# A change to a kernel

A Trainium2 kernel in Tile for eight cores. Each change is traced through the code before it is run; then its result is given, and at the end why.

## The inputs

From the reference program:

~~~python
kernel_name = 'mk_early_fusion_d1_tok_img1024_r4_38bcdd'
~~~

The reference program's inputs, by name, type and shape, before any split over the cores:

~~~text
x: bfloat16 [64, 3, 84, 84]
txt: bfloat16 [64, 77, 256]
L0_tok_W: bfloat16 [768, 256]
L0_attn_Wq: bfloat16 [256, 256]
L0_attn_Wk: bfloat16 [256, 256]
L0_attn_Wv: bfloat16 [256, 256]
L0_attn_gq: bfloat16 [16]
L0_attn_gk: bfloat16 [16]
L0_attn_Wo: bfloat16 [256, 256]
L0_attn_bo: bfloat16 [256]
L0_attn_ln_w: bfloat16 [256]
L0_attn_ln_b: bfloat16 [256]
L0_ffn_Wg: bfloat16 [256, 8]
L0_ffn_W1: bfloat16 [8, 256, 1024]
L0_ffn_b1: bfloat16 [8, 1024]
L0_ffn_W2: bfloat16 [8, 1024, 256]
L0_ffn_b2: bfloat16 [8, 256]
~~~

## The kernel

This version passes the check below. Parts that the changes do not touch are left out, as marked.

~~~python
import concourse.bass as bass
import concourse.tile as tile
from concourse import mybir
BF = mybir.dt.bfloat16
F16 = mybir.dt.float16
F32 = mybir.dt.float32
I32 = mybir.dt.int32
U32 = mybir.dt.uint32
ALU = mybir.AluOpType
ACT = mybir.ActivationFunctionType
AX = mybir.AxisListType
NB, T, NI, NT, D = 8, 102, 25, 77, 256
E, F, CAP = 8, 1024, 3264
GROUPS = [(0, 2), (2, 5), (5, 8)]
EPS = 1e-5
THRESH, SHARP = 0.29514, 15.0
SL = 128
Q = 4
def input_shard_spec():
    m = ("core_a", "core_b", "hbm")
    return {"x": (m, None, None, None), "txt": (m, None, None)}
def kernel(tc, ins, outs):
    nc = tc.nc
    V, S, G, PE, SP = nc.vector, nc.scalar, nc.gpsimd, nc.tensor, nc.sync
    x, txt, out = ins["x"], ins["txt"], outs[0]
    PSUM = bass.MemoryType.PSUM
    from contextlib import ExitStack
    es = ExitStack()
    with es:
        cp = es.enter_context(tc.tile_pool(name="const", bufs=1))
        wk = es.enter_context(tc.tile_pool(name="work", bufs=2))
        psp = es.enter_context(tc.tile_pool(name="psp", bufs=4, space=PSUM))
        BANKS = {"ps": 4, "av": 2, "yp": 1, "lg": 1}
        def ps(name, shape=(128, 512), dt=F32, tag="ps"):
            return psp.tile(list(shape), dt, name=name, tag=tag, bufs=BANKS[tag])
        def after(later, earlier):
            tc.add_manual_dep(later.ins, earlier.ins.name,
                              mybir.DependencyInfo(mybir.DependencyClass.NoSync, mybir.DependencyReason.DATA),
                              reason="accumulation groups share a bank")
        def behind(later, earlier, why):
            tc.add_manual_dep(later.ins, earlier.ins.name,
                              mybir.DependencyInfo(mybir.DependencyClass.Sync, mybir.DependencyReason.DATA), reason=why)
        ET = mybir.EngineType
        order = tc.manual_schedule(engines={ET.PE, ET.DVE, ET.Activation})
        order.__enter__()
        early = ExitStack()
        pre_p = early.enter_context(tc.tile_pool(name="early", bufs=1))
        xs = pre_p.tile([96, 5, 4, 84], BF, name="xs")
        xq = x[:, :, 0:80, :].rearrange("b c (pi j r) w -> j (b c) pi (r w)", pi=5, j=4)
        for j in range(4):
            (SP if j % 2 == 0 else S).dma_start(out=xs[24 * j:24 * j + 24].rearrange("p pi r w -> p pi (r w)"), in_=xq[j])
        Ht = pre_p.tile([NT, NB, D], BF, name="Ht")
        SP.dma_start(out=Ht[:], in_=txt[:, :, :].rearrange("b t d -> t b d"))
        wraw = {}
        for n in ("Wq", "Wk", "Wv", "Wo"):
            wraw[n] = cp.tile([128, 2, D], BF, name="r" + n)
        sv = cp.tile([128, 128], BF, name="sv")
        V.memset(sv[:], 0.0)
        SP.dma_start(out=sv[0:2, :], in_=ins["L0_attn_ln_w"][:].rearrange("(k p) -> k p", p=128))
        SP.dma_start(out=sv[2:4, :], in_=ins["L0_attn_ln_b"][:].rearrange("(k p) -> k p", p=128))
        ones = cp.tile([128, 128], BF, name="ones")
        G.memset(ones[:], 1.0)
        half = cp.tile([128, 8], F32, name="half")
        V.memset(half[:], -0.5)
        warm = cp.tile([1, 1], F32, name="warm")
        S.activation(warm[:], half[0:1, 0:1], ACT.Gelu)
        ident = cp.tile([128, 128], BF, name="ident")
        G.affine_select(out=ident[:], in_=ones[:], pattern=[[-1, 128]], compare_op=ALU.is_equal, fill=0.0,
                        base=0, channel_multiplier=1)
        for n in ("Wq", "Wk"):
            G.dma_start(out=wraw[n][:], in_=ins["L0_attn_" + n][:, :].rearrange("(k p) d -> p k d", p=128))
        tw = pre_p.tile([128, 6, D], BF, name="tw")
        G.dma_start(out=tw[:], in_=ins["L0_tok_W"][:, :].rearrange("(k p) d -> p k d", p=128))
        H = cp.tile([128, NB, D], F32, name="H")
        bo = cp.tile([128, D], BF, name="bo")
        wg = cp.tile([128, 2, E], BF, name="wg")
        b2 = cp.tile([128, E, D], BF, name="b2")
        W1 = cp.tile([128, E, 2, F], BF, name="W1")
        W2 = cp.tile([128, E, 8, D], BF, name="W2")
        b1r = cp.tile([128, E, 2, 128], BF, name="b1r")
        xp = pre_p.tile([96, 4, 400], BF, name="xp")
        scr = nc.dram_tensor("patch_scr", [600, 256], BF)
        for r in range(4):
            (S.copy if r % 2 == 0 else V.tensor_copy)(
                xp[:, r, :].rearrange("p (pw pi pj) -> p pw pi pj", pi=5, pj=5),
                xs[:, :, r, 0:80].rearrange("p pi (pj pw) -> p pw pi pj", pj=5))
        xst = SP.dma_start(out=scr[:, :].rearrange("r i -> (r i)").rearrange("(q j e) -> j q e", j=4, e=1600),
                           in_=xp[:].rearrange("p r e -> p (r e)"))
        un = pre_p.tile([128, 5, 256], BF, name="un")
        und = SP.dma_start(out=un[:120, :, :], in_=scr[:, :].rearrange("(a p) i -> p a i", p=120))
        upper = cp.tile([128, 128], BF, name="upper")
        hsel = cp.tile([128, 8], BF, name="hsel")
        htmp = cp.tile([128, 8], BF, name="htmp")
        G.affine_select(out=htmp[:], in_=ones[:, :8], pattern=[[-16, 8]], compare_op=ALU.is_ge, fill=0.0,
                        base=0, channel_multiplier=1)
        G.affine_select(out=hsel[:], in_=htmp[:], pattern=[[16, 8]], compare_op=ALU.is_ge, fill=0.0,
                        base=15, channel_multiplier=-1)
        hall = pre_p.tile([32, 4, 128], BF, name="hall")
        hall2 = pre_p.tile([32, 4, 128], BF, name="hall2")
        on4 = ones[:32, :].unsqueeze(1).broadcast_to([32, 4, 128])
        G.affine_select(out=hall[:], in_=on4, pattern=[[128, 4], [1, 128]], compare_op=ALU.is_ge, fill=0.0,
                        base=0, channel_multiplier=-16)
        G.affine_select(out=hall2[:], in_=hall[:], pattern=[[-128, 4], [-1, 128]], compare_op=ALU.is_ge, fill=0.0,
                        base=15, channel_multiplier=16)
        pk = pre_p.tile([32, 2, 16], F32, name="pk")
        G.affine_select(out=pk[:], in_=ones[:32, :32].rearrange("p (j k) -> p j k", j=2), pattern=[[-1, 2], [-2, 16]],
                        compare_op=ALU.is_equal, fill=0.0, base=0, channel_multiplier=1)
        gv2 = cp.tile([2, 128], BF, name="gv2")
        G.dma_start(out=gv2[0:1, :], in_=ins["L0_attn_gq"][:].unsqueeze(0).unsqueeze(0).broadcast_to([1, 8, 16]))
        G.dma_start(out=gv2[1:2, :], in_=ins["L0_attn_gk"][:].unsqueeze(0).unsqueeze(0).broadcast_to([1, 8, 16]))
        cb = cp.tile([128, 1], F32, name="cb")
        G.memset(cb[:], -0.5 * SHARP * THRESH)
        G.affine_select(out=upper[:], in_=ones[:], pattern=[[1, 128]], compare_op=ALU.is_gt, fill=0.0,
                        base=0, channel_multiplier=-1)
        iof = cp.tile([128, 128], F32, name="iof")
        G.iota(iof[:], pattern=[[1, 128]], base=0, channel_multiplier=0, allow_small_or_imprecise_dtypes=True)
        ioe = cp.tile([128, E], F32, name="ioe")
        G.iota(ioe[:], pattern=[[SL, E]], base=0, channel_multiplier=0, allow_small_or_imprecise_dtypes=True)
        io16 = cp.tile([128, 128], F16, name="io16")
        G.tensor_scalar(io16[:], iof[:], -1000.0, 1.0, op0=ALU.add, op1=ALU.mult)
        onf = pre_p.tile([128, T], F32, name="onf")
        G.memset(onf[:], 1.0)
        shf = pre_p.tile([128, T], F32, name="shf")
        G.affine_select(out=shf[:], in_=onf[:], pattern=[[-1, T]], compare_op=ALU.is_equal, fill=0.0,
                        base=NI, channel_multiplier=1)
        shi = pre_p.tile([128, 4, NI], F32, name="shi")
        G.affine_select(out=shi[:], in_=onf[:, :NI].unsqueeze(1).broadcast_to([128, 4, NI]), pattern=[[-32, 4], [-1, NI]],
                        compare_op=ALU.is_equal, fill=0.0, base=0, channel_multiplier=1)
        trif = cp.tile([128, 8, 8], F32, name="trif")
        G.affine_select(out=trif[:], in_=onf[:, :64].rearrange("p (a b) -> p a b", a=8), pattern=[[1, 8], [-1, 8]],
                        compare_op=ALU.is_gt, fill=0.0, base=0, channel_multiplier=0)
        bsel = cp.tile([128, 4, SL], BF, name="bsel")
        G.affine_select(out=bsel[:], in_=ones[:].unsqueeze(1).broadcast_to([128, 4, SL]), pattern=[[-1, 4], [0, SL]],
                        compare_op=ALU.is_equal, fill=0.0, base=0, channel_multiplier=1)
        row0 = cp.tile([128, 128], BF, name="row0")
        G.affine_select(out=row0[:], in_=ones[:], pattern=[[0, 128]], compare_op=ALU.is_equal, fill=0.0,
                        base=0, channel_multiplier=1)
        RW = 3 * T + 128
        ress = [cp.tile([128, RW], F16, name=f"res{j}") for j in range(8)]
        for t_ in ress:
            G.memset(t_[:, 4 * T:], 0.0)
        hl = G.dma_start(out=H[NI:T, :, :], in_=txt[:, :, :].rearrange("b t d -> t b d"))
        rest = [hl] + [SP.dma_start(out=wraw[n][:], in_=ins["L0_attn_" + n][:, :].rearrange("(k p) d -> p k d", p=128))
                       for n in ("Wv", "Wo")] + [
                SP.dma_start(out=bo[:], in_=ins["L0_attn_bo"][:].unsqueeze(0).broadcast_to([128, D])),
# ... lines 146 to 152 left out
        def lnln(mv, rows, nb, tag, res, eng=V):
            ab = wk.tile([128, 2, nb], F32, name="ab", tag=tag + "ab")
# ... lines 155 to 159 left out
            y = wk.tile([128, 2 * nb], F32, name="rs_y", tag=tag + "y")
# ... lines 161 to 163 left out
            else:
                t = wk.tile([128, 2 * nb], F32, name="rs_t", tag=tag + "t")
                ti = wk.tile([128, 2 * nb], I32, name="rs_i", tag=tag + "i")
# ... lines 167 to 177 left out
            sc = wk.tile([128, nb], F32, name="sc", tag=tag + "sc")
# ... lines 179 to 182 left out
            V.tensor_tensor(sc[r], sc[r], y[r, nb:2 * nb], op=ALU.mult)
        def drain(*gens):
            gens = list(gens)
            while gens:
                for g in list(gens):
                    if next(g, "end") == "end":
                        gens.remove(g)
        x1T = cp.tile([128, 2, NB, T], BF, name="x1T")
        qp = cp.tile([128, 2, 2, NB, T], BF, name="qp")
        kk = cp.tile([128, 2, NB, T], BF, name="kk")
        def qkproj(cs, cols, nb, half, t0, w, rawt, sqt, sq):
            for c in cs:
                i, m = c // 2, c % 2
                pt = ps("qk")
                for k in range(2):
                    PE.matmul(pt[:, :cols], lhsT=wqk[:, k, i, 128 * m:128 * m + 128], rhs=x1T[:, k, half:half + nb, t0:t0 + w],
                              start=k == 0, stop=k == 1)
                S.activation(rawt[:, c, :], pt[:, :cols], ACT.Identity, bias=bqk[:, c:c + 1])
                sq.tensor_tensor(sqt[:, c, :], rawt[:, c, :], rawt[:, c, :], op=ALU.mult)
                yield
        def invnorm(ss, rows, n, tag, res):
            y = pre_p.tile([128, n], F32, name="in_y", tag=tag + "y")
            t = pre_p.tile([128, n], F32, name="in_t", tag=tag + "t")
            ti = pre_p.tile([128, n], I32, name="in_i", tag=tag + "i")
            rn = pre_p.tile([128, n], BF, name="rn", tag=tag + "rn")
            r = slice(0, rows)
            res.append(rn)
            V.tensor_scalar(ti[r], ss.bitcast(I32), 1, None, op0=ALU.logical_shift_right)
            yield
            V.tensor_scalar(y[r].bitcast(I32), ti[r], -1, 0x5F1FFFF9, op0=ALU.mult, op1=ALU.add)
            yield
            V.tensor_tensor(t[r], y[r], ss, op=ALU.mult)
            yield
            V.tensor_tensor(t[r], t[r], y[r], op=ALU.mult)
            yield
            V.scalar_tensor_tensor(t[r], t[r], -2.38924456, y[r], op0=ALU.add, op1=ALU.mult)
            yield
            V.tensor_scalar(rn[r], t[r], -0.703952253, 1e12, op0=ALU.mult, op1=ALU.min)
        stt_ = wk.tile([128, NB, 6], F32, name="stt_", tag="stt_")
        mvt = wk.tile([128, NB, 2], F32, name="mvt", tag="mvt")
        sct_ = cp.tile([128, NB], F32, name="sct_")
        rawt = [pre_p.tile([128, 4, Q * NT], BF, name=f"raw{q}") for q in range(2)]
        sqt = [pre_p.tile([128, 4, Q * NT], BF, name=f"sq{q}") for q in range(2)]
        x1p, rnt, lt = {}, [[], []], [[], []]
        def text_stats(q):
            for b in range(Q * q, Q * q + Q):
                V.bn_stats(stt_[:NT, b, :], Ht[:, b, :])
                yield
            for b in range(Q * q, Q * q + Q):
                V.bn_aggr(mvt[:NT, b, :], stt_[:NT, b, :])
                yield
        def text_ln(q, eng):
            return lnln(mvt[:, Q * q:Q * q + Q, :], NT, Q, f"lt{q}", lt[q], eng)
        def text_x1(q):
            V.tensor_copy(sct_[:NT, Q * q:Q * q + Q], lt[q][1][:NT, :])
            x1p[q] = ps("x1p", (128, 2, Q, 128), BF)
            for bb in range(Q):
                b = Q * q + bb
                x1 = wk.tile([128, D], BF, name="x1", tag="x1", bufs=4)
                V.tensor_scalar(x1[:NT], Ht[:, b, :], mvt[:NT, b, 0:1], lt[q][0][:NT, Q + bb:Q + bb + 1], op0=ALU.subtract, op1=ALU.mult)
                for m in range(2):
                    PE.transpose(x1p[q][:, m, bb, :NT], x1[:NT, 128 * m:128 * m + 128], ident[:NT, :NT])
        def text_x1T(q):
            for m in range(2):
                S.copy(x1T[:, m, Q * q:Q * q + Q, NI:T], x1p[q][:, m, :, :NT])
        def text_qk(q, cs, sq):
            return qkproj(cs, Q * NT, Q, Q * q, NI, NT, rawt[q], sqt[q], sq)
        def text_ss(q):
            sst = ps("sst", tag="lg" if q == 0 else "yp")
            for bb in range(Q):
                for c in range(4):
                    o0 = 32 * bb + 8 * c
                    PE.matmul(sst[:NT, o0:o0 + 8], lhsT=sqt[q][:, c, NT * bb:NT * bb + NT], rhs=hsel[:], start=True, stop=True)
            return invnorm(sst[:NT, :128], NT, 128, f"it{q}", rnt[q])
        def text_rnT(q):
            tp = ps("rnp", (128, Q, 256), BF)[:32]
            for bb in range(Q):
                PE.transpose(tp[:, bb, :NT], rnt[q][0][:NT, 32 * bb:32 * bb + 32], ident[:NT, :NT])
            rnT = wk.tile([32, Q, NT], BF, name="rnT", tag="rnT")
            S.copy(rnT[:], tp[:, :, :NT])
            return rnT
        def text_norm(q, rnT, vs):
            for v in vs:
                c = v // 2 if v < 4 else v - 2
                rb = ps("rb")
                PE.matmul(rb[:, :Q * NT], lhsT=hrow[:, v, :], rhs=rnT[:].rearrange("h b t -> h (b t)"), start=True, stop=True)
                o = (qp[:, v // 2, v % 2, :, :] if v < 4 else kk[:, v - 4, :, :])[:, Q * q:Q * q + Q, NI:T]
                if v >= 4:
                    rs_ = wk.tile([128, Q * NT], BF, name="rs_", tag="rs_")
                    S.copy(rs_[:], rb[:, :Q * NT])
                    rb = rs_
                (V if v < 4 else G).tensor_tensor(o, rb[:, :Q * NT].rearrange("p (b t) -> p b t", b=Q),
                                rawt[q][:, c, :].rearrange("p (b t) -> p b t", b=Q), op=ALU.mult)
                yield
        def smalls():
            par = pre_p.tile([32, 2], F32, name="par")
            V.reduce_sum(par[:], pk[:], axis=AX.X)
            yield
            for v in range(6):
                if v < 4:
                    V.tensor_scalar(hrow[:, v, :], hall2[:, v // 2, :], par[:, v % 2:v % 2 + 1], None, op0=ALU.mult)
                else:
                    V.tensor_copy(hrow[:, v, :], hall2[:, v - 2, :])
                yield
            gps = ps("gps", (128, 1024), BF, tag="yp")
            PE.transpose(gps[:, :2], gv2[:, :], ident[:2, :2])
            gT = cp.tile([128, 2], F32, name="gT")
            V.tensor_copy(gT[:], gps[:, :2])
            yield
            for i in range(2):
                for m in range(2):
                    V.tensor_scalar(gsel[:, i, m, 16 * i + 8 * m:16 * i + 8 * m + 8], hsel[:], gT[:, i:i + 1], None, op0=ALU.mult)
                    yield
        hrow = cp.tile([32, 6, 128], BF, name="hrow")
        gsel = cp.tile([128, 2, 2, 32], BF, name="gsel")
        V.memset(gsel[:], 0.0)
        unT = pre_p.tile([128, 2, NB, 96], BF, name="unT")
        V.memset(unT[:, :, :, 75:96], 0.0)
        vps = ps("vps", (128, 1024), BF)
        PE.transpose(vps[:, :4], sv[:4, :], ident[:4, :4])
        vT = cp.tile([128, 4], F32, name="vT")
        S.copy(vT[:], vps[:, :4])
        lnb = cp.tile([128, 2], BF, name="lnb")
        S.copy(lnb[:], vps[:, 2:4])
        wqk = cp.tile([128, 2, 2, D], BF, name="wqk")
        for i, n in enumerate(("Wq", "Wk")):
            for k in range(2):
                S.activation(wqk[:, k, i, :], wraw[n][:, k, :], ACT.Copy, scale=vT[:, k:k + 1])
        bps = ps("bps")
        for i, n in enumerate(("Wq", "Wk")):
            for m in range(2):
                for k in range(2):
                    mi = PE.matmul(bps[:, 2 * i + m:2 * i + m + 1], lhsT=wraw[n][:, k, 128 * m:128 * m + 128],
                                   rhs=lnb[:, k:k + 1], start=k == 0, stop=k == 1)
                    if i + m > 0 and k == 0:
                        after(mi, last)
                    last = mi
        bqk = cp.tile([128, 4], F32, name="bqk")
        S.copy(bqk[:], bps[:, :4])
        sm = smalls()
        drain(text_stats(0))
        drain(text_ln(0, V))
        text_x1(0)
        text_x1T(0)
        drain(text_stats(1))
        ln1 = text_ln(1, G)
        for _ in range(3):
            next(ln1)
        for _ in text_qk(0, range(4), V):
            next(sm)
            next(sm)
        for hf in range(2):
            tp = ps("ups", (128, 1024), BF)
            for a in range(5):
                PE.transpose(tp[:, 120 * a:120 * a + 120], un[:120, a, 128 * hf:128 * hf + 128], ident[:120, :120])
            (V.tensor_copy if hf == 0 else S.copy)(unT[:, hf, :, :75], tp[:, :600].rearrange("p (b u) -> p b u", b=NB))
        in0 = text_ss(0)
        sti = wk.tile([128, 2, 6], F32, name="sti", tag="sti")
        mvi = wk.tile([128, 2, 2], F32, name="mvi", tag="mvi")
        emb = [ps("emb", tag="av") for q in range(2)]
        for q in range(2):
            n = 0
            for j in range(3):
                for hf in range(2):
                    for bb in range(Q):
                        PE.matmul(emb[q][32 * bb:32 * bb + 32, :D], lhsT=unT[:, hf, Q * q + bb, j:96:3], rhs=tw[:, 2 * j + hf, :],
                                  start=n == 0, stop=n == 5)
                    n += 1
        drain(ln1)
        text_x1(1)
        for q in range(2):
            V.bn_stats(sti[:, q, :], emb[q][:, :D])
            V.bn_aggr(mvi[:, q, :], sti[:, q, :])
        li = []
        lni = lnln(mvi, 128, 2, "li", li, G)
        for _ in range(3):
            next(lni)
        text_x1T(1)
        drain(in0)
        rnT0 = text_rnT(0)
        ri, sci = li
        nmi = wk.tile([128, 1], F32, name="nmi", tag="nmi")
        V.scalar_tensor_tensor(nmi[:], mvi[:, 1, 0:1], -1.0, ri[:, 3:4], op0=ALU.mult, op1=ALU.mult)
        for q in range(2):
            x1 = wk.tile([128, D], BF, name="x1i", tag="x1i")
            if q == 0:
                V.tensor_scalar(x1[:], emb[q][:, :D], mvi[:, q, 0:1], ri[:, 2 + q:3 + q], op0=ALU.subtract, op1=ALU.mult)
            else:
                S.activation(x1[:], emb[q][:, :D], ACT.Identity, bias=nmi[:, 0:1], scale=ri[:, 3:4])
            tp = ps("x1ip", (128, 1024), BF, tag="lg" if q == 0 else "yp")
            for m in range(2):
                PE.transpose(tp[:, 128 * m:128 * m + 128], x1[:, 128 * m:128 * m + 128], ident[:])
            (V.tensor_copy if q == 0 else S.copy)(
                x1T[:, :, Q * q:Q * q + Q, 0:NI], tp[:, :256].rearrange("p (m b t) -> p m b t", m=2, b=Q)[:, :, :, :NI])
        drain(text_norm(0, rnT0, (0, 1)), sm)
        rawi = pre_p.tile([128, 4, NB * NI], BF, name="rawi")
        sqi = pre_p.tile([128, 4, NB * NI], BF, name="sqi")
        drain(qkproj(range(4), NB * NI, NB, 0, 0, NI, rawi, sqi, V))
        drain(lni)
        ssi = ps("ssi", tag="lg")
        for q in range(2):
            for c in range(4):
                PE.matmul(ssi[:100, 32 * q + 8 * c:32 * q + 8 * c + 8], lhsT=sqi[:, c, 100 * q:100 * q + 100], rhs=hsel[:],
                          start=True, stop=True)
        rni = []
        drain(invnorm(ssi[:100, :64], 100, 64, "ii", rni))
        rni = rni[0]
        drain(text_norm(0, rnT0, (4, 2, 5, 3)))
        def H_img(bs):
            for b in bs:
                S.copy(H[0:NI, b, :], emb[b // Q][32 * (b % Q):32 * (b % Q) + NI, :D])
        H_img(range(2))
        tp = ps("rnpi", (128, 1024), BF, tag="yp")
        for q in range(2):
            PE.transpose(tp[:32, 100 * q:100 * q + 100], rni[:100, 32 * q:32 * q + 32], ident[:100, :100])
        rnTi = wk.tile([32, 200], BF, name="rnTi", tag="rnTi")
        S.copy(rnTi[:], tp[:32, :200])
        for v in (0, 1, 4, 2, 3, 5):
            c = v // 2 if v < 4 else v - 2
            rb = ps("rbi")
            PE.matmul(rb[:, :NB * NI], lhsT=hrow[:, v, :], rhs=rnTi[:], start=True, stop=True)
            o = (qp[:, v // 2, v % 2, :, :] if v < 4 else kk[:, v - 4, :, :])[:, :, 0:NI]
            V.tensor_tensor(o, rb[:, :NB * NI].rearrange("p (b t) -> p b t", b=NB),
                            rawi[:, c, :].rearrange("p (b t) -> p b t", b=NB), op=ALU.mult)
        sc2 = cp.tile([128, NB, 2], F32, name="sc2")
        G.memset(sc2[:, :, 0], 1.0)
        def v_scale(q):
            sps = ps("sps", tag="yp")
            PE.matmul(sps[:T, 0:Q], lhsT=shf[:NT, :], rhs=sct_[:NT, Q * q:Q * q + Q], start=True, stop=False, skip_group_check=True)
            for bb in range(Q):
                PE.matmul(sps[:NI, bb:bb + 1], lhsT=shi[:, bb, :], rhs=sci[:, q:q + 1],
                          start=False, stop=bb == Q - 1, skip_group_check=True)
            V.tensor_copy(sc2[:T, Q * q:Q * q + Q, 1], sps[:T, :Q])
        v_scale(0)
        H_img(range(2, 8))
        for b_ in (b2, b1r):
            G.memset(b_[:], 0.0)
        SP.dma_start(out=b2[0:1], in_=ins["L0_ffn_b2"][:, :].unsqueeze(0))
        SP.dma_start(out=b1r[0:4], in_=ins["L0_ffn_b1"][:, :].rearrange("e (a f p) -> f e a p", a=2, p=128))
        def text1():
            drain(text_qk(1, (0, 1), G))
            yield
            drain(text_qk(1, (2, 3), G))
            yield
            drain(text_ss(1))
            yield
            rnT = text_rnT(1)
            yield
            drain(text_norm(1, rnT, (4, 0, 1)))
            yield
            drain(text_norm(1, rnT, (5, 2, 3)))
            v_scale(1)
            for b in range(NB):
                G.tensor_tensor(H[:T, b, :], H[:T, b, :], bo[:T, :], op=ALU.add)
        GR = [{"gi": gi, "b0": b0, "nb": b1 - b0} for gi, (b0, b1) in enumerate(GROUPS)]
        state = {}
        cnt = cp.tile([128, 17], F32, name="cnt")
        V.memset(cnt[:], 0.0)
        top = cp.tile([1, 8], F32, name="top")
        V.memset(top[:], 0.0)
        mv2 = cp.tile([128, NB, 2], F32, name="mv2")
        def stage2(b):
            gt = wk.tile([128, 2, 16], F32, name="gt", tag="gt", bufs=3)
            gv = wk.tile([128, D], BF, name="gv", tag="gv", bufs=3)
            vp = ps("vp")
            for k in range(2):
                last = PE.matmul(vp[:T, :D], lhsT=x1T[:, k, b, :], rhs=wraw["Wv"][:, k, :], start=k == 0, stop=k == 1)
            n = 0
            for v in range(6):
                i, m = (0, v // 2) if v < 4 else (1, v - 4)
                mi = PE.matmul(vp[:T, 256:288], lhsT=qp[:, m, v % 2, b, :] if i == 0 else kk[:, m, b, :], rhs=gsel[:, i, m, :],
                               start=v == 0, stop=v == 5)
                if v == 0:
                    after(mi, last)
            V.tensor_tensor(gt[:T], vp[:T, 256:288].rearrange("p (a h) -> p a h", a=2),
                            sc2[:T, b, :].unsqueeze(2).broadcast_to([T, 2, 16]), op=ALU.mult)
            V.tensor_tensor(gv[:T].rearrange("p (h d) -> p h d", d=16), vp[:T, :D].rearrange("p (h d) -> p h d", d=16),
                            gt[:T, 1, :].unsqueeze(2).broadcast_to([T, 16, 16]), op=ALU.mult)
            yield
            for j in range(4):
                sp = ps("sp")
                for m in range(2):
                    PE.matmul(sp[:T, 2 * T * m:2 * T * m + 2 * T], lhsT=kk[32 * j:32 * j + 32, m, b, :],
                              rhs=qp[32 * j:32 * j + 32, m, :, b, :], start=True, stop=True)
                res = ress[4 * (b % 2) + j]
                S.activation(res[:T, :4 * T], sp[:T, :4 * T], ACT.Tanh, bias=cb[:T, 0:1], scale=0.5 * SHARP)
                if j % 2 == 1:
                    yield
            av = ps("av", tag="av")
            PE.matmul(av[:, :D], lhsT=ones[:T, :], rhs=gv[:T, :], start=True, stop=False, skip_group_check=True)
            for j in range(4):
                res = ress[4 * (b % 2) + j]
                for s4 in range(4):
                    h = 8 * (s4 // 2) + 2 * j + s4 % 2
                    mi = PE.matmul(av[:, 16 * h:16 * h + 16], lhsT=res[:T, T * s4:T * s4 + 128], rhs=gv[:T, 16 * h:16 * h + 16],
                                   start=False, stop=(j == 3 and s4 == 3), skip_group_check=True)
            coll = wk.tile([128, D], BF, name="coll", tag="coll")
            V.tensor_tensor(coll[:T].rearrange("p (h d) -> p h d", d=16), av[:T, :D].rearrange("p (h d) -> p h d", d=16),
                            gt[:T, 0, :].unsqueeze(2).broadcast_to([T, 16, 16]), op=ALU.mult)
            yield
            tp = ps("cp", (128, 1024), BF)
            for m in range(2):
                PE.transpose(tp[:, 128 * m:128 * m + T], coll[:T, 128 * m:128 * m + 128], ident[:T, :T])
            cT = wk.tile([128, 2, T], BF, name="cT", tag="cT")
            V.tensor_copy(cT[:], tp[:, :256].rearrange("p (m t) -> p m t", m=2)[:, :, :T])
            yield
            for k in range(2):
                PE.matmul(av[:T, 256:512], lhsT=cT[:, k, :], rhs=wraw["Wo"][:, k, :], start=k == 0, stop=k == 1)
            V.tensor_tensor(H[:T, b, :], H[:T, b, :], av[:T, 256:512], op=ALU.add)
            st2 = wk.tile([128, 6], F32, name="st2", tag="st2")
            V.bn_stats(st2[:T, :], H[:T, b, :])
            V.bn_aggr(mv2[:T, b, :], st2[:T, :])
        acc = cp.tile([128, 24], BF, name="acc")
        V.memset(acc[:], 0.0)
        for gd in GR:
            gd["x2"] = cp.tile([128, gd["nb"], D], BF, name=f"x2_{gd['gi']}")
            G.memset(gd["x2"][96:128], 0.0)
            gd["pm"] = cp.tile([128, gd["nb"], 8], F32, name=f"pm_{gd['gi']}")
            G.memset(gd["pm"][96:128], 0.0)
            gd["n"] = cp.tile([1, 12], I32, name=f"n32_{gd['gi']}")
            for j, c_ in enumerate((1, SL, 4, 2)):
                G.memset(gd["n"][:, 8 + j:9 + j], c_)
        def onehot(gd, ep):
            for e in (2 * ep, 2 * ep + 1):
                for i in range(gd["nb"]):
                    V.tensor_scalar(gd["S"][:, i, e, :], io16[:, :SL], gd["pm"][:, i, e:e + 1], None, op0=ALU.is_equal)
        def stage3(gd):
            gi, b0, nb, x2, pm, n32 = (gd[n] for n in ("gi", "b0", "nb", "x2", "pm", "n"))
            a2 = wk.tile([128, nb], F32, name="a2", tag="a2")
            V.tensor_scalar(a2[:T], mv2[:T, b0:b0 + nb, 1], EPS, None, op0=ALU.add)
            r2 = wk.tile([128, nb], F32, name="r2", tag="r2")
            G.tensor_tensor(r2[:T], a2[:T], half[:T, :nb], op=ALU.pow)
            yield
            nm = wk.tile([128, nb], F32, name="nm", tag="nm")
            V.scalar_tensor_tensor(nm[:T], mv2[:T, b0:b0 + nb, 0], -1.0, r2[:T], op0=ALU.mult, op1=ALU.mult)
            lgp = ps("lgp", tag="lg")
            x2T = wk.tile([128, nb, 2, T], BF, name="x2T", tag="x2T", bufs=1)
            for i in range(nb):
                if i % 2 == 0:
                    S.activation(x2[:T, i, :], H[:T, b0 + i, :], ACT.Identity, bias=nm[:T, i:i + 1], scale=r2[:T, i:i + 1])
                else:
                    V.tensor_scalar(x2[:T, i, :], H[:T, b0 + i, :], mv2[:T, b0 + i, 0:1], r2[:T, i:i + 1],
                                    op0=ALU.subtract, op1=ALU.mult)
            yield
            tp = ps("x2p", (128, nb, 2, 128), BF)
            for i in range(nb):
                for m in range(2):
                    PE.transpose(tp[:, i, m, :T], x2[:T, i, 128 * m:128 * m + 128], ident[:T, :T])
            V.tensor_copy(x2T[:], tp[:, :, :, :T])
            yield
            last = None
# ... lines 534 to 539 left out
            lg = wk.tile([128, nb, 8], F32, name="lg", tag="lg")
            S.copy(lg[:T].rearrange("p b e -> p (b e)"), lgp[:T, :8 * nb])
            mx = wk.tile([128, nb, 8], F32, name="mx", tag="mx")
            ix = wk.tile([128, nb, 8], U32, name="ix", tag="ix")
            for i in range(nb):
                V.max(mx[:T, i, :], lgp[:T, 8 * i:8 * i + 8])
            for i in range(nb):
                V.max_index(ix[:T, i, :], mx[:T, i, :], lg[:T, i, :])
            mk = cp.tile([128, nb, 24], BF, name=f"mk_{gi}")
            gd["mk"] = mk
# ... lines 550 to 554 left out
            pp = lgp[:T, 32:32 + 24 * nb].rearrange("p (b e) -> p b e", e=24)
            mi = PE.matmul(pp, lhsT=upper[:T, :T], rhs=mk[:T], start=True, stop=False, skip_group_check=True)
            after(mi, last)
            for sh in range(1, nb):
                PE.matmul(pp[:, sh:nb, :], lhsT=ones[:T, :T], rhs=mk[:T, 0:nb - sh, :], start=False, stop=False, skip_group_check=True)
            last = PE.matmul(pp, lhsT=ones[:T, :T], rhs=acc[:T, :].unsqueeze(1).broadcast_to([T, nb, 24]),
                             start=False, stop=True, skip_group_check=True)
            for i in range(nb):
                mi = PE.matmul(lgp[0:1, 128:136], lhsT=ones[:T, 0:1], rhs=mk[:T, i, 16:24], start=i == 0, stop=i == nb - 1)
# ... lines 564 to 568 left out
            Sm = late.tile([128, nb, E, SL], BF, name="S_", tag="S_")
            gd["S"] = Sm
            for ep in range(1 if gi < len(GROUPS) - 1 else 4):
                onehot(gd, ep)
            lp = cp.tile([128, nb, 24], F32, name=f"lp_{gi}")
# ... lines 574 to 578 left out
            if gi < len(GROUPS) - 1:
                row = wk.tile([128, nb, 8], F32, name="row", tag="row")
                V.tensor_tensor(row[:T], lp[:T, :, 16:24], ioe[:T].unsqueeze(1).broadcast_to([T, nb, 8]), op=ALU.add)
                idf = wk.tile([128, 2, nb], F32, name="idf", tag="idf")
                rw = wk.tile([128, nb, 8], F32, name="rw", tag="rw")
# ... lines 584 to 586 left out
                idx = cp.tile([128, 2, nb], U32, name=f"idx_{gi}")
                gd["idx"] = idx
                V.tensor_scalar(idx[:T], idf[:T], float(E * SL - 1), None, op0=ALU.min)
            d = wk.tile([128, nb, 8], F32, name="d", tag="d")
            V.tensor_tensor(d[:T], mx[:T, :, 0:1].broadcast_to([T, nb, 8]), lg[:T], op=ALU.subtract)
            th = wk.tile([128, nb, 8], F32, name="th", tag="th")
            S.activation(th[:T], d[:T], ACT.Tanh, scale=0.5)
            nu = wk.tile([128, nb, 8], F32, name="nu", tag="nu")
# ... lines 595 to 598 left out
            z = wk.tile([128, nb], F32, name="z", tag="z")
            V.reduce_sum(z[:T], nu[:T], axis=AX.X)
            V.tensor_tensor(nu[:T], nu[:T], mk[:T, :, 8:16], op=ALU.mult)
            w12 = cp.tile([128, 2, nb], F32, name=f"w12_{gi}")
# ... lines 603 to 608 left out
        def exchange():
            thr = cp.tile([128, 16], F32, name="thr")
            state["thr"] = thr
            cps = ps("cps", tag="lg")
            PE.matmul(cps[:, :16], lhsT=ones[:T, :], rhs=acc[:T, 0:16], start=True, stop=True)
            V.tensor_copy(cnt[:, :16], cps[:, :16])
            V.reduce_max(cnt[0:1, 16:17], top[:], axis=AX.X)
            call = cp.tile([128, 8, 17], F32, name="call")
# ... lines 617 to 621 left out
            pre = cp.tile([128, 8, 16], F32, name="pre")
            big = cp.tile([1, 2], F32, name="big")
            V.reduce_max(big[:, 0:1], call[0:1, :, 16], axis=AX.X)
            flag = cp.tile([1, 1], I32, name="flag")
# ... lines 626 to 629 left out
            off = cp.tile([128, 8], F32, name="off")
# ... lines 631 to 634 left out
        def experts(gd):
            gi, nb, x2, Sm = gd["gi"], gd["nb"], gd["x2"], gd["S"]
            gd["ydr"] = nc.dram_tensor(f"y_rows{gi}", [E * SL, D], BF)
            xes, hs, ys = {}, {}, {}
            shp = {}
            for eng, et in ((PE, ET.PE), (S, ET.Activation), (V, ET.DVE)):
# ... lines 641 to 644 left out
                rg = [eng.shape_register(8 * (gi % 2) + e) for e in range(E)]
                rows2 = (one, one) if et == ET.PE else (wide, four) if et == ET.Activation else (wide, two)
                for e in range(E):
                    shp[et, e] = rg[e]
# ... lines 649 to 656 left out
            def dispatch(ep):
# ... lines 658 to 669 left out
                xe = late.tile([128, 2, 2, SL], BF, name="xe", tag="xe")
# ... lines 671 to 674 left out
            def layer1(e):
# ... lines 676 to 678 left out
                for a in range(2):
                    hp = ps("hp", (128, 4, SL))
                    PE.matmul(hp[:].shape_from_register(shp["PE4", e]), lhsT=b1r[:, e, a, :],
                              rhs=bsel[:].shape_from_register(shp["PE4", e]), start=True, stop=False, skip_group_check=True)
                    for f in range(4):
                        for m in range(2):
                            PE.matmul(hp[:, f, :].shape_from_register(shp[ET.PE, e]),
                                      lhsT=W1[:, e, m, 128 * (4 * a + f):128 * (4 * a + f) + 128],
                                      rhs=xes[e // 2][:, e % 2, m, :].shape_from_register(shp[ET.PE, e]),
                                      start=False, stop=(f == 3 and m == 1), skip_group_check=True)
                    r = shp[ET.Activation, e]
                    S.activation(hT[:, 4 * a:4 * a + 4, :].shape_from_register(r), hp[:].shape_from_register(r), ACT.Gelu)
            def layer2(e):
                ep, e2 = e // 2, e % 2
                if e2 == 0:
                    ys[ep] = ps("yp", (128, 2, D), tag="yp")
                yp = ys[ep]
                mi = PE.matmul(yp[:, e2, :], lhsT=row0[:], rhs=b2[:, e, :], start=True, stop=False)
                if "ylast" in state:
                    after(mi, state["ylast"])
                for f in range(8):
                    mi = PE.matmul(yp[:, e2, :], lhsT=hs[e][:, f, :], rhs=W2[:, e, f, :], start=False, stop=f == 7)
                state["ylast"] = mi
                if e2 == 1:
                    y = late.tile([128, 2, D], BF, name="y", tag="y" if gi < len(GROUPS) - 1 else f"yl{ep}", bufs=2 if gi < len(GROUPS) - 1 else 1)
                    if gi < len(GROUPS) - 1:
                        S.copy(y[:], yp[:])
                    else:
                        for h in range(2):
                            S.activation(y[:, h, :], yp[:, h, :], ACT.Copy, scale=gd["ws"][:, 2 * ep + h:2 * ep + h + 1])
                    gd.setdefault("y", []).append(y)
                    if gi < len(GROUPS) - 1:
# ... lines 711 to 722 left out
        def weights(gd):
            gi, b0, nb = gd["gi"], gd["b0"], gd["nb"]
            mk, lp, w12, thr = gd["mk"], gd["lp"], gd["w12"], state["thr"]
            kf = cp.tile([128, nb, 16], F32, name=f"kf{gi}")
# ... lines 727 to 732 left out
            wt = cp.tile([128, nb, 2], F32, name=f"wt{gi}")
            gd["wt"] = wt
            V.reduce_sum(wt[:T], kf[:T].rearrange("p b (k e) -> p b k e", k=2), axis=AX.X)
            if gi == len(GROUPS) - 1:
                wf = cp.tile([128, nb, 8], BF, name="wf")
                V.tensor_tensor(wf[:T], kf[:T, :, 0:8], kf[:T, :, 8:16], op=ALU.add)
                wsp = ps("wsp", tag="lg")
                last = None
                for e in range(E):
# ... lines 742 to 746 left out
                ws = cp.tile([128, E], F32, name="ws")
                V.tensor_copy(ws[:], wsp[:, :E])
                gd["ws"] = ws
        def store(gd, i, fin, pool=None):
            b0 = gd["b0"]
            ev = (pool or evp).tile([128, 8, D], BF, name="ev", tag="ev")
            with tc.collective(replica_groups=[list(range(8))], shared_outs=[ev[:T]], sems=1) as cc:
                (rs,) = cc.sems
                cc.remote_dma_broadcast_einops(ev[:T], fin, remote_sem=rs, repeat="R p f -> S p R f")
                cc.wait_inc(rs, 16, acquire=[ev[:T]])
            ov = out[:, :, :].rearrange("(r b) t d -> t r b d", r=8)
            SP.dma_start(out=ov[0:96, :, b0 + i, :], in_=ev[0:96])
            (S if gd["gi"] == len(GROUPS) - 1 else G).dma_start(out=ov[96:T, :, b0 + i, :], in_=ev[96:T])
        def combine(gd):
            gi, b0, nb = gd["gi"], gd["b0"], gd["nb"]
            wt, idx = gd["wt"], gd["idx"]
            for i in range(nb):
                fin = late.tile([128, D], BF, name="fin", tag="fin")
                hy = late.tile([128, D], F32, name="hy", tag="hy")
                for kk_ in range(2):
                    yk = late.tile([128, D], BF, name="yk", tag=f"yk{kk_}")
                    G.indirect_dma_start(out=yk[:T, :], out_offset=None, in_=gd["ydr"][:, :],
                                         in_offset=bass.IndirectOffsetOnAxis(ap=idx[:T, kk_, i:i + 1], axis=0))
                    V.scalar_tensor_tensor(hy[:T] if kk_ == 0 else fin[:T, :], yk[:T, :], wt[:T, i, kk_:kk_ + 1],
                                           H[:T, b0 + i, :] if kk_ == 0 else hy[:T], op0=ALU.mult, op1=ALU.add)
                store(gd, i, fin[:T, :])
        def slots_T(gd):
            gd["ST"] = []
            for i in range(gd["nb"]):
                sp = ps("swp", (128, E, 128), BF)
                for e in range(E):
                    PE.transpose(sp[:, e, :T], gd["S"][:T, i, e, :], ident[:T, :T])
                ST = late.tile([128, E, T], BF, name="ST", tag=f"ST{i}", bufs=1)
                (V.tensor_copy if i % 2 == 0 else S.copy)(ST[:], sp[:, :, :T])
                gd["ST"].append(ST)
        def combine_last(gd):
            ops = [ps("op", tag="av" if i < 2 else "lg") for i in range(gd["nb"])]
            for e in range(E):
                for i in range(gd["nb"]):
                    PE.matmul(ops[i][:T, :D], lhsT=gd["ST"][i][:, e, :], rhs=gd["y"][e // 2][:, e % 2, :], start=e == 0, stop=e == E - 1)
                    if i == gd["nb"] - 1 and e < E - 1:
                        yield
            for i in range(gd["nb"]):
                fin = late.tile([128, D], BF, name="fin", tag="fin")
                V.tensor_tensor(fin[:T, :], ops[i][:T, :D], H[:T, gd["b0"] + i, :], op=ALU.add)
                store(gd, i, fin[:T, :])
        def dense(dp_):
            for gd in GR:
                nb, b0 = gd["nb"], gd["b0"]
                n = nb * T
                wd = dp_.tile([128, 3, E], F32, name="wd", tag="wd")
                V.tensor_tensor(wd[:T, :nb], gd["kf"][:T, :, 0:8], gd["kf"][:T, :, 8:16], op=ALU.add)
                tp = ps("xdp", (128, nb, 2, 128), BF)
                for i in range(nb):
                    for m in range(2):
                        PE.transpose(tp[:, i, m, :T], gd["x2"][:T, i, 128 * m:128 * m + 128], ident[:T, :T])
                xd = dp_.tile([128, 2, 3, T], BF, name="xd", tag="xd")
                V.tensor_copy(xd[:, :, :nb, :].rearrange("p m b t -> p b m t"), tp[:, :, :, :T])
                ac = dp_.tile([128, 3, D], F32, name="ac", tag="ac")
                V.tensor_copy(ac[:T, :nb], H[:T, b0:b0 + nb, :])
                for e in range(E):
                    hd = dp_.tile([128, 8, 3 * T], BF, name="hd", tag="hd")
                    for f in range(8):
                        hp = ps("hd_")
                        PE.matmul(hp[:, :n], lhsT=b1r[:, e, f // 4, :], rhs=bsel[:, f % 4, 0:1].broadcast_to([128, n]), start=True, stop=False)
                        for m in range(2):
                            PE.matmul(hp[:, :n], lhsT=W1[:, e, m, 128 * f:128 * f + 128],
                                      rhs=xd[:, m, :nb, :].rearrange("p b t -> p (b t)"), start=False, stop=m == 1)
                        S.activation(hd[:, f, :n], hp[:, :n], ACT.Gelu)
                    for i in range(nb):
                        yp = ps("yd", tag="av")
                        PE.matmul(yp[:T, :D], lhsT=row0[:, :T], rhs=b2[:, e, :], start=True, stop=False)
                        for f in range(8):
                            PE.matmul(yp[:T, :D], lhsT=hd[:, f, T * i:T * i + T], rhs=W2[:, e, f, :], start=False, stop=f == 7)
                        V.scalar_tensor_tensor(ac[:T, i, :], yp[:T, :D], wd[:T, i, e:e + 1], ac[:T, i, :], op0=ALU.mult, op1=ALU.add)
                for i in range(nb):
                    fin = dp_.tile([128, D], BF, name="find", tag="fin")
                    V.tensor_copy(fin[:T], ac[:T, i, :])
                    store(gd, i, fin[:T, :], dp_)
        def step(g, n=1):
            for _ in range(n):
                if next(g, "end") == "end":
                    return False
            return True
        att = [stage2(b) for b in range(NB)]
        rt_ = [stage3(gd) for gd in GR]
# ... lines 833 to 835 left out
        def fill(r, part):
            for w in plan.get(r, ("", ""))[part].split():
                step(t1 if w == "t" else (rt_ if w[0] == "r" else ex)[int(w[1])])
        t1 = text1()
        for r in range(-1, NB + 2):
# ... lines 841 to 851 left out
            if r == 3:
                early.close()
                fast = es.enter_context(ExitStack())
                late = fast.enter_context(tc.tile_pool(name="late", bufs=2, reuse_waits="tile"))
                evp = fast.enter_context(tc.tile_pool(name="evp", bufs=3, reuse_waits="tile"))
                hTs = [late.tile([128, 8, SL], BF, name=f"hT{j}", bufs=1) for j in range(3)]
# ... lines 858 to 890 left out
        with tc.If(flag > 0):
            with tc.tile_pool(name="dense", bufs=2) as dp_:
                dense(dp_)
~~~

## The check

Each version is built for the chip and then run in the instruction-level simulator with its race detector on. The run must end, and the outputs must be finite and agree with the reference within bounds. A version can fail by a data race, a semaphore race, a deadlock, NaN or inf, wrong values, a read of memory that it has not written, or a refusal by the build. The simulator fills memory that was never written with NaN and refuses most reads of bytes that still belong to an earlier tile. Tile gives a tile its slot at its first write; tiles of one tag take their slots in the order in which the code first writes them, while other ready work may be reordered; a deadlock over slots is found when the kernel is built.

## Change 1, to the kernel above

~~~diff
--- before.py
+++ after.py
@@ -37,6 +37,10 @@
             tc.add_manual_dep(later.ins, earlier.ins.name,
                               mybir.DependencyInfo(mybir.DependencyClass.NoSync, mybir.DependencyReason.DATA),
                               reason="accumulation groups share a bank")
+        def spin(n, cols=512):
+            jp = ps("spin", tag="yp")
+            for _ in range(n):
+                PE.matmul(jp[:, :cols], lhsT=ident[:], rhs=wraw["Wq"][:].rearrange("p k d -> p (k d)")[:, :cols], start=True, stop=True)
         def behind(later, earlier, why):
             tc.add_manual_dep(later.ins, earlier.ins.name,
                               mybir.DependencyInfo(mybir.DependencyClass.Sync, mybir.DependencyReason.DATA), reason=why)
@@ -321,14 +325,16 @@
         S.copy(bqk[:], bps[:, :4])
         sm = smalls()
         drain(text_stats(0))
+        spin(8)
         drain(text_ln(0, V))
         text_x1(0)
         text_x1T(0)
+        spin(2)
         drain(text_stats(1))
         ln1 = text_ln(1, G)
         for _ in range(3):
             next(ln1)
-        for _ in text_qk(0, range(4), V):
+        for _ in text_qk(0, (0, 1, 2), V):
             next(sm)
             next(sm)
         for hf in range(2):
@@ -336,6 +342,9 @@
             for a in range(5):
                 PE.transpose(tp[:, 120 * a:120 * a + 120], un[:120, a, 128 * hf:128 * hf + 128], ident[:120, :120])
             (V.tensor_copy if hf == 0 else S.copy)(unT[:, hf, :, :75], tp[:, :600].rearrange("p (b u) -> p b u", b=NB))
+        for _ in text_qk(0, (3,), V):
+            next(sm)
+        spin(1)
         in0 = text_ss(0)
         sti = wk.tile([128, 2, 6], F32, name="sti", tag="sti")
         mvi = wk.tile([128, 2, 2], F32, name="mvi", tag="mvi")
@@ -358,8 +367,6 @@
         for _ in range(3):
             next(lni)
         text_x1T(1)
-        drain(in0)
-        rnT0 = text_rnT(0)
         ri, sci = li
         nmi = wk.tile([128, 1], F32, name="nmi", tag="nmi")
         V.scalar_tensor_tensor(nmi[:], mvi[:, 1, 0:1], -1.0, ri[:, 3:4], op0=ALU.mult, op1=ALU.mult)
@@ -374,7 +381,8 @@
                 PE.transpose(tp[:, 128 * m:128 * m + 128], x1[:, 128 * m:128 * m + 128], ident[:])
             (V.tensor_copy if q == 0 else S.copy)(
                 x1T[:, :, Q * q:Q * q + Q, 0:NI], tp[:, :256].rearrange("p (m b t) -> p m b t", m=2, b=Q)[:, :, :, :NI])
-        drain(text_norm(0, rnT0, (0, 1)), sm)
+        drain(in0)
+        rnT0 = text_rnT(0)
         rawi = pre_p.tile([128, 4, NB * NI], BF, name="rawi")
         sqi = pre_p.tile([128, 4, NB * NI], BF, name="sqi")
         drain(qkproj(range(4), NB * NI, NB, 0, 0, NI, rawi, sqi, V))
@@ -387,7 +395,7 @@
         rni = []
         drain(invnorm(ssi[:100, :64], 100, 64, "ii", rni))
         rni = rni[0]
-        drain(text_norm(0, rnT0, (4, 2, 5, 3)))
+        drain(text_norm(0, rnT0, (4, 5, 0, 1, 2, 3)), sm)
         def H_img(bs):
             for b in bs:
                 S.copy(H[0:NI, b, :], emb[b // Q][32 * (b % Q):32 * (b % Q) + NI, :D])
~~~

### Trace

1. The hunks in the diff's order.
 - Hunk 1 adds `spin(n, cols=512)`. It takes a `ps` tile of tag `yp` (one buffer), issues n matmuls into `jp[:, :512]`, and reads `ident` and `wraw["Wq"]`.
 - Hunk 2 adds `spin(8)` before `drain(text_ln(0, V))` and `spin(2)` after `text_x1T(0)`. It also cuts the first `text_qk(0, ...)` loop to chunks 0, 1, 2.
 - Hunk 3 runs chunk 3 after the `ups` transposes with one `next(sm)`, then `spin(1)`, then the unchanged `in0 = text_ss(0)` (tag `lg`).
 - Hunk 4 removes `drain(in0)` and `rnT0 = text_rnT(0)` from their place after `text_x1T(1)`.
 - Hunk 5 puts those two lines after the image `x1ip` loop (tags `lg`, `yp`) and removes `drain(text_norm(0, rnT0, (0, 1)), sm)`.
 - Hunk 6 runs all six norm chunks together, with `sm`, after the image `invnorm`.

2. `spin` operands. `lhsT=ident[:]` is [128, 128] BF and the rhs is `[128, 2*256]` viewed as 512 BF columns. The output is 512 fp32 = 2048 bytes, exactly one bank, which the Trainium skill's PSUM page gives as the limit of one matmul output. Who writes the operands? `ident` comes from `G.affine_select` and `wraw["Wq"]` from the `G.dma_start` loop over `("Wq", "Wk")`. Both are traced well above, and `bps` reads that same Wq tile before the first spin. No unwritten read here. Each matmul has `start=True, stop=True`, so the repeated overwrites need no sum.

3. Tag `yp`, one buffer. The `jp` tiles have no reader, so each is free after its own last matmul.
 - The first three users are now `spin(8)`, `spin(2)` and `spin(1)`.
 - Then comes `x1ip` at q=1, read by `S.copy` just behind its transposes.
 - Then `gps` from `sm`, read by `V.tensor_copy(gT[:], gps[:, :2])` in the same resume, before the yield.
 - Then `rnpi`, read by `S.copy(rnTi...)`, and later `sps`.
 Is any reader of one of these traced behind the next one's first write? No; every read is traced before the next user, so the `yp` chain closes.

4. `smalls` count. Resume 1 does `par`; resumes 2 to 7 do `hrow` v=0 to 5; resume 8 does `gps` and `gT`; resumes 9 to 12 do `gsel`.
 - Before the change, four trips of two resumes made 8.
 - Now three trips make 6 (through v=4), and the chunk-3 trip makes 7 (v=5).
 Does `text_norm` read an unwritten `hrow`? All six rows are traced by resume 7, before `drain(text_norm(0, rnT0, (4, 5, 0, 1, 2, 3)), sm)`. The remaining five resumes fit in that drain, since `drain` runs every generator to its end. `gsel` is first read in `stage2`, traced later. Closed.

5. Chunk 3 of `text_qk`. `qkproj` with `cs=(3,)` gives i=1, m=1, and writes `rawt[0][:, 3, :]` and `sqt[0][:, 3, :]` from columns NI to T of `x1T`, batches 0 to 3. `text_ss(0)` then reads c = 0..3, all traced by then. `rawt[0]` is read by `text_norm` much later. Closed.

6. Tag `lg`, one buffer: `BANKS = {"ps": 4, "av": 2, "yp": 1, "lg": 1}`. `text_ss(0)` runs `sst = ps("sst", tag="lg" if q == 0 else "yp")`, writes 16 matmuls into it, and returns `invnorm(sst[:NT, :128], ...)`. `invnorm` contains `yield`, so calling it traces nothing. The reads of `ss` are `V.tensor_scalar(ti[r], ss.bitcast(I32), ...)` and `V.tensor_tensor(t[r], y[r], ss, op=ALU.mult)`. Both are traced only when the generator is resumed. Where is `in0` resumed first?

7. Following `in0` in the new code: after `in0 = text_ss(0)` come the `emb` matmuls, `drain(ln1)`, `text_x1(1)`, the `bn_stats` pairs, three `next(lni)`, `text_x1T(1)` and `nmi`. None of them resumes `in0`. Next is the loop `for q in range(2)`.
 - At q=0, `V.tensor_scalar(x1[:], emb[q]...)` runs.
 - Then `tp = ps("x1ip", (128, 1024), BF, tag="lg" if q == 0 else "yp")` is first written by `PE.transpose(tp[:, 0:128], ...)`.
 - Then `V.tensor_copy(x1T[:, :, 0:4, 0:NI], tp...)` reads it.
 - q=1 uses `yp` and `S.copy`.
 Only after both trips does `drain(in0)` trace the two reads of `sst`.

8. Does the second `lg` tile get a slot? The sole slot belongs to `sst` until its release, and that release depends on all accessors of `sst`, including the two Vector reads in `invnorm`. `x1ip` is later than `sst` in the tag, and its first write is the q=0 transpose on PE. So that transpose waits for both Vector reads.

9. Can Vector make the reads early? `tc.manual_schedule(engines={ET.PE, ET.DVE, ET.Activation})` is entered near the top and covers Vector, so its instructions keep the code's order. The Trainium skill's PSUM page also describes the VectorE queue as strict FIFO. In that order `V.tensor_copy` of q=0 stands ahead of `invnorm`'s first operation. The copy needs the q=0 transposes, which need the slot, which needs `invnorm`'s reads, which stand behind the copy. The cycle closes: PE transpose → release of `sst` → Vector `invnorm` → Vector `tensor_copy` → the same PE transpose.

10. Is there a way out through another slot? `ps` passes `bufs=BANKS[tag]`, which is 1 for `lg`, and PSUM's eight banks are filled by 4+2+1+1. Before the change `drain(in0)` preceded the loop, so both reads were traced before `x1ip`. That line is exactly what moved. The suspicion stands, with no dependence on timing or data.

11. The remaining places, briefly.
 - `rnT0` is now made after the loop from tag `ps`, and its `S.copy` follows at once.
 - `ssi` (tag `lg`) is read by a directly drained `invnorm`.
 - In `text_norm` with v=4, 5 first, `rs_` is copied to SBUF before Pool multiplies, so Pool touches no PSUM.
 - `rnT0` lives in `wk` under `rnT` with two buffers, and its next tile comes in `text1`.
 None of these adds a fault. The left-out lines of `lnln` do not touch `lg` on what is printed: it receives SBUF statistics.

12. Weighing. The `spin` matmuls, the `smalls` count and the split chunk all close. The `lg` order does not: one buffer, a second tile first written ahead of the first tile's last reads, and a Vector order that pins those reads behind a consumer of the second tile. This holds on every schedule and is met when slots are assigned at build, before any value is computed. The forecast is a slot deadlock found by the build.

Verdict before the run: it deadlocks (chance of passing: 3 in 100).

### Result

The version deadlocked.

~~~text
concourse.bass_interp.DeadlockException: Deadlock detected!
Tile x1ip_479 (needed by I-480, InstMatmult from kernel.py::381) is waiting for a slot of tag 'lg' of pool 'psp' (bufs=1); all of that tag's slots are held by sst_374.
If the tiles on a line above must be live at the same time, raise bufs= for their tag or give some of them another tag.
Core 0, ins I-481, InstMatmult from kernel.py::381 deadlocked waiting for instruction I-480, InstMatmult from kernel.py::381 to start in instruction I-481
Core 0, ins I-482, InstTensorCopy from kernel.py::382 deadlocked waiting for instruction I-481, InstMatmult from kernel.py::381 to complete in instruction I-482
Core 0, ins I-482, InstTensorCopy from kernel.py::382 deadlocked waiting for instruction I-480, InstMatmult from kernel.py::381 to complete in instruction I-482
Core 0, ins I-486, InstMatmult from kernel.py::381 deadlocked waiting for instruction I-481, InstMatmult from kernel.py::381 to start in instruction I-486
Core 0, ins I-493, InstTensorScalarPtr from kernel.py::214 deadlocked waiting for instruction I-482, InstTensorCopy from kernel.py::382 to start in instruction I-493
Core 0, ins I-494, InstTensorScalarPtr from kernel.py::216 deadlocked waiting for instruction I-493, InstTensorScalarPtr from kernel.py::214 to complete in instruction I-494
Core 0, ins I-495, InstTensorTensor from kernel.py::218 deadlocked waiting for instruction I-494, Ins
~~~

## Trying a fix

Steps 7 to 9 found it: I-480 is the q=0 transpose (line 381), `sst_374` the holder of `lg`, I-482 the copy (382), I-493 `invnorm`'s first operation (214). The message is cut after I-495. Tag `ps` frees `x1ip` from `sst` and keeps the moved drain.

~~~diff
--- before.py
+++ after.py
@@ -377,5 +377,5 @@
             else:
                 S.activation(x1[:], emb[q][:, :D], ACT.Identity, bias=nmi[:, 0:1], scale=ri[:, 3:4])
-            tp = ps("x1ip", (128, 1024), BF, tag="lg" if q == 0 else "yp")
+            tp = ps("x1ip", (128, 1024), BF, tag="ps" if q == 0 else "yp")
             for m in range(2):
                 PE.transpose(tp[:, 128 * m:128 * m + 128], x1[:, 128 * m:128 * m + 128], ident[:])
~~~

The q=0 transposes no longer need the slot of `sst`, so the copy and then `invnorm` can run, and `ssi` takes `lg` after both reads. The tile fills one bank, and `ps` already has four; earlier `ps` tiles, `x1p` included, have their reads traced before it. PSUM stays at eight banks. The remaining risk is a second fault hidden by the deadlock, in `spin` or in the reordered norms; none shows in the printed lines. Chance of passing: 92 in 100.

The patched version passed the check.

The run confirms the cure within this check; the patched version was not run on a chip. Only the q=0 tile changes its tag, so the moved drain and the other hunks stay, and no order is added beyond the reuse of the four buffers of `ps`. It gives up one of the `ps` buffers until the q=0 copy. `sst` at q=0 could probably have taken `ps` instead, untested. No hunk was run alone.

## Why change 1 failed

The deciding rule is in the check's description: tiles of one tag are first written in the order in which the code writes them, and a deadlock over slots is found when the kernel is built. `BANKS` gives `lg` its single buffer, and `manual_schedule` keeps Vector in code order. In the passing kernel the same tag expression stood in the loop, and `drain(in0)` ahead of the loop protected it.

On a chip. The build stops while the instructions are being ordered, so no program exists and nothing reaches a chip.

The trace in hindsight. The forecast before the first run was right. Steps 6 to 9 decided it, and they hold: step 6 saw that calling `invnorm` traces no read, step 7 found where `in0` is first resumed, and steps 8 and 9 added the slot and Vector's order.

Step 11's remark on `lnln` rested partly on left-out lines; nothing in the cycle needed it. Step 9 inferred Vector's order from `manual_schedule`, and the message bears it out. The run of the patched version, which differs from the failing one only in a tag, found no fault in what steps 2 to 5 closed about `spin`, the `yp` chain, the `smalls` count and chunk 3, as far as this check reaches.

To carry over. When the drain of a generator is moved later, find the tile it still has to read and look for another tile of the same one-buffer tag first written in between, whose own write or reader stands ahead of those reads on an engine kept in code order. With n buffers, the tile to look for is a later one of the tag that would find all n slots held, one of them by the tile the generator still has to read.
